# A change to a kernel

A Trainium2 kernel in Tile for eight cores. Each change is traced through the code before it is run; then its result is given, and at the end why.

## The inputs

From the reference program:

~~~python
kernel_name = 'mk_vit_tower_d1_tok_img512_r4_bef040'
~~~

The reference program's inputs, by name, type and shape, before any split over the cores:

~~~text
x: bfloat16 [128, 3, 224, 224]
L0_tok_W: bfloat16 [128, 2352]
L0_tok_b: bfloat16 [128]
L0_tok_class_token: bfloat16 [1, 128]
L0_tok_pos_embed: bfloat16 [65, 128]
L0_attn_W_ih: bfloat16 [512, 128]
L0_attn_W_hh: bfloat16 [512, 128]
L0_attn_b_ih: bfloat16 [512]
L0_attn_b_hh: bfloat16 [512]
L0_ffn_router_w: bfloat16 [16, 128]
L0_ffn_router_b: bfloat16 [16]
L0_ffn_w1: bfloat16 [16, 512, 128]
L0_ffn_b1: bfloat16 [16, 512]
L0_ffn_w2: bfloat16 [16, 128, 512]
L0_ffn_b2: bfloat16 [16, 128]
~~~

## The kernel

This version passes the check below. Parts that the changes do not touch are left out, as marked.

~~~python
import heapq
import numpy as np
import ml_dtypes
import concourse.bass as bass
import concourse.tile as tile
from concourse import mybir
from concourse.kernels.custom_comms.mesh import tile_mesh_allgather_device
FP32 = mybir.dt.float32
BF16 = mybir.dt.bfloat16
ALU = mybir.AluOpType
ACT = mybir.ActivationFunctionType
AX = mybir.AxisListType
ET = mybir.EngineType
GATES = (2, 1, 0, 3)
NB = 16
NE = 16
EPS = 1e-5
CAP = 48
RC = 1
GROUP8 = [list(range(8))]
def input_shard_spec():
    return {"x": (("core_a", "core_b", "hbm"), None, None, None)}
class Op:
    __slots__ = ("eng", "dur", "lat", "fn", "prio", "chain", "deps", "users", "ndep", "ready", "start", "idx", "expire")
class Planner:
    LAT = {"PE": 200, "ACT": 160, "DVE": 135, "POOL": 150, "DMA": 0}
    def __init__(self):
        self.ops = []
        self.last_w = {}
        self.readers = {}
    def op(self, eng, dur, fn, r=(), w=(), prio=0.0, chain=False, ready=0.0):
        o = Op()
        o.eng, o.dur, o.fn, o.prio, o.chain, o.ready = eng, dur, fn, prio, chain, ready
# ... lines 34 to 59 left out
        free = dict.fromkeys(engines, 0.0)
# ... lines 61 to 126 left out
def kernel(tc, ins, outs):
# ... lines 128 to 133 left out
    T, V, A, P = nc.tensor, nc.vector, nc.scalar, nc.gpsimd
    idn_np = np.zeros((128, 256), np.float32)
    idn_np[:, 0:128] = np.eye(128)
    idn_np[0:8, 128:256] = np.tile(np.eye(8), (1, 16))
# ... lines 138 to 151 left out
    with const as const, rowp as rowp, ps as ps:
        def st(shape, dt, name):
            return const.tile(shape, dt, name=name)
        def pt(shape, dt, name):
            return ps.tile(shape, dt, name=name)
# ... lines 157 to 160 left out
        nb = pt([128, 4, 128], FP32, "norm")
        def half(bank):
            return bank[:, 0:2, :].rearrange("p a b -> p (a b)").bitcast(BF16).rearrange("p (c k) -> p c k", c=4)
# ... lines 164 to 166 left out
        pc = [0]
        def prep_slot(full=False):
            pc[0] += 1
            if full:
                return full_banks[pc[0] % 5]
            return preps[pc[0] % 4]
        w1T = st([128, 64, 128], BF16, "w1T")
        idn = st([128, 256], BF16, "idn")
        ident = idn[:, 0:128]
# ... lines 176 to 193 left out
        w2T = [st([128, 4, 512], BF16, "w2T%d" % i) for i in range(4)]
# ... lines 195 to 199 left out
        def load(q, key, dst, src, ready):
            q.dma_start(out=dst, in_=src)
            pl.op("DMA", 0, None, w=[key], ready=ready)
        def load_x(r, ready):
            for c in range(3):
                load(
                    nc.sync,
                    "xt%d" % r,
                    xt[r][c * 28 : (c + 1) * 28, :, :],
                    x[:, c, r * 28 : (r + 1) * 28, :].rearrange("b p w -> p b w"),
                    ready,
                )
        w1v = w1.rearrange("e f d -> (e f) d")
        w2v = w2.rearrange("e d f -> (e d) f")
        def loadT(key, dst, src, ready):
            nc.sync.dma_start_transpose(out=dst, in_=src)
            pl.op("DMA", 0, None, w=[key], ready=ready)
        def load_w(k, ready):
            loadT("w1n%d" % k, w1n[k][:], w1v[2048 * k : 2048 * k + 2048, :], ready)
            loadT("w2T%d" % k, w2T[k][:], w2v[512 * k : 512 * k + 512, :], ready + 1800)
# ... lines 220 to 255 left out
        S = [st([128, 6, NB], FP32, "S%d" % i) for i in range(3)]
        V.memset(S[0][:], 0.0)
        PE1 = 66
        floor = [0.0]
        def pe_(n, fn, r, w, prio, chain=False, each=PE1):
            pl.op("PE", n * each, fn, r, w, prio, chain, floor[0])
        def dve(cols, fn, r, w, prio, chain=False):
            pl.op("DVE", (64 + cols) / 0.96, fn, r, w, prio, chain, floor[0])
        def act(cols, fn, r, w, prio, chain=False, src=61):
            pl.op("ACT", (src + cols) / 1.2, fn, r, w, prio, chain, floor[0])
        def pool(dur, fn, r, w, prio):
            pl.op("POOL", dur, fn, r, w, prio, False, floor[0])
        def f():
            T.matmul(prb[:, 0, :], warm[:], warm[:], start=True, stop=True, skip_group_check=True)
        pe_(1, f, [], ["warm"], -100, each=107)
        def keep_warm():
            T.matmul(prb[:, 0, :], warm[:], warm[:], start=False, stop=True, skip_group_check=True)
# ... lines 273 to 280 left out
        def gate_scale(src, skey, dst, dkey, sc, prio):
            for slot in range(4):
                def f(slot=slot):
                    k = sc * (0.5 if slot else 1.0)
                    A.activation(dst[:, slot, :], src[:, GATES[slot], :], ACT.Copy, scale=k)
                act(128, f, [skey], [dkey + str(slot)], prio)
        def prep_ih(prio):
            bank, bk = hp[1], "hp1"
            def f():
                T.matmul(bank[:].rearrange("p a b -> p (a b)"), hot, brow[32:34, :], start=True, stop=False)
            pe_(2, f, ["idn", "brow"], [bk], -6.5, each=160)
            def f():
                T.matmul(bank[:].rearrange("p a b -> p (a b)"), cent, wih_n[:, 0, :], start=False, stop=True)
            pe_(2, f, ["wih_n", "cst"], [bk], prio, each=135)
            gate_scale(bank, bk, wihT, "wihT", 1.0, prio)
        WT = st([84, 28, 128], BF16, "WT")
        def wt(k):
            pv, pk = prep_slot(True)
            pv = half(pv)
            on_act = k in (0, 3, 5)
            def f():
                for j in range(4):
                    T.transpose(pv[:, j, :], Wn[:, :, 4 * k + j], ident)
            pe_(4, f, ["Wn", "idn"], [pk], -7, each=75)
            def f():
                (A.copy if on_act else V.tensor_copy)(WT[:, 4 * k : 4 * k + 4, :], pv[0:84, :, :])
            (act if on_act else dve)(512 if on_act else 256, f, [pk], ["WT%d" % k], -7)
        for k in range(7):
            wt(k)
        prep_ih(-9)
        gate_scale(whh_n[:].rearrange("p o (g d) -> p (o g) d", g=4), "whh_n", whhT, "whhT", 0.5, -3)
        def pexp(lo, hi, prio):
            n = (hi - lo) * 128
            def f():
                T.matmul(nb[:, 0 : hi - lo, :], idn[0:8, 128:256], peq[0:8, lo:hi, :], start=True, stop=True)
            pe_(2 * (hi - lo), f, ["idn", "peq"], ["nb"], prio)
            def f():
                V.tensor_copy(perep[:, lo:hi, :], nb[:, 0 : hi - lo, :])
            dve(n, f, ["nb"], ["perep%d" % r for r in range(lo, hi)], prio)
        pexp(0, 1, -3)
        def ln_stats(src, skey, n, tag, key, prio):
# ... lines 322 to 325 left out
            def f():
                V.bn_stats(s6[:], src)
            dve(128, f, [skey], [key + "s6"], prio)
            def f():
                V.bn_aggr(mv[:], s6[:])
            dve(8, f, [key + "s6"], [key + "mv"], prio)
            def f():
                V.tensor_scalar(ve[:], mv[:, 1:2], EPS, None, ALU.add)
            dve(1, f, [key + "mv"], [key + "ve"], prio)
            def f():
                P.tensor_tensor(rs[:], ve[:], epc[:n], ALU.pow)
            pool(505, f, [key + "ve"], [key + "rs"], prio)
            return mv, rs
        tok_c = st([1, 128], FP32, "tok_c")
        def f():
            V.tensor_tensor(tok_c[:], clsrow[:], pe0[:], ALU.mult)
        dve(128, f, ["cls", "pe0"], ["tok_c"], -6)
        mvc, rsc = ln_stats(tok_c[:], "tok_c", 1, "c", "c", -6)
        lnc = st([1, 128], BF16, "lnc")
        V.memset(lnc[:], 1.0)
        def f():
            V.tensor_scalar(lnc[:, 0:127], tok_c[:, 0:127], mvc[:, 0:1], rsc[:], ALU.subtract, ALU.mult)
        dve(128, f, ["tok_c", "cmv", "crs"], ["lnc"], -6)
        lnTc = st([128, NB], BF16, "lnTc")
        def f():
            T.matmul(sm[:, 16:32], lnc[:], ones[:, 0:NB], start=True, stop=True)
        pe_(1, f, ["lnc"], ["nb"], -11)
        def f():
            V.tensor_copy(lnTc[:], sm[:, 16:32])
        dve(16, f, ["nb"], ["lnTc"], -6)
        def gates_bank(r, lnT, lkey, n, prio):
            b = r % 2
            def f():
                for g in range(4):
                    T.matmul(xg[b][:, g, 0:n], wihT[:, g, :], lnT, start=(g == 0), stop=(r < 0 and g == 3), skip_group_check=True)
            pe_(4, f, ["wihT0", "wihT1", "wihT2", "wihT3", lkey], ["xg%d" % b], prio)
        gates_bank(-1, lnTc[:], "lnTc", NB, -11)
# ... lines 363 to 367 left out
        def tokens(r, prio):
            xv = xt[r][:].rearrange("k b (q w) -> k (b q) w", w=28)
            bk = "xg%d" % (r % 2)
            tokmm = xg[r % 2][:, 0, :]
            tokT = xg[r % 2][:, 0, 0:64].bitcast(BF16)
            def f():
                T.matmul(tokmm, ones[:], btr[0:1, :], start=True, stop=False)
            pe_(1, f, ["bt"], [bk], prio, each=160)
            for w in range(28):
                def f(w=w):
                    T.matmul(tokmm, xv[..., w], WT[:, w, :], start=False, stop=(w == 27))
                gate = []
                if r > 1:
                    q = w // 8
                    gate = ["G%d_%d" % ((r - 1, q - 1) if q else (r - 2, 7))]
                pe_(1, f, ["xt%d" % r, "WT%d" % (w // 4)] + gate, [bk], prio)
            def f():
                V.tensor_tensor(tok[r][:], tokmm, perep[:, r, :], ALU.mult)
            dve(128, f, [bk, "perep%d" % r], ["tok%d" % r], prio)
            mv, rs = ln_stats(tok[r][:], "tok%d" % r, 128, "t%d" % (r % 2), "t%d" % (r % 2), prio)
            i = r % 2
            ln = lnb[i]
            def f():
                V.tensor_scalar(ln[:, 0:127], tok[r][:, 0:127], mv[:, 0:1], rs[:], ALU.subtract, ALU.mult)
            dve(180, f, ["tok%d" % r, "t%dmv" % i, "t%drs" % i], ["lnb%d" % i], prio)
            def f():
                T.transpose(tokT, ln[:], ident)
            pe_(1, f, ["lnb%d" % i], [bk], prio)
            def f():
                V.tensor_copy(lnT[i][:].rearrange("d (q b) -> d q b", q=8), tokT.rearrange("d (b q) -> d q b", q=8))
            dve(128, f, [bk], ["lnT%d" % i], prio)
            gates_bank(r, lnT[i][:], "lnT%d" % i, 128, prio)
        rws = st([16, 128], BF16, "rws")
        rwT = st([128, 16], BF16, "rwT")
        def prep_small(prio):
            pv, pk = prep_slot()
            def f():
                P.tensor_tensor(rws[:, 0:127], rwn[:, 0:127], rwn[:, 127:128].to_broadcast([16, 127]), ALU.subtract)
                P.tensor_copy(rws[:, 127:128], rbn[:])
            pool(500, f, ["rwn", "rbn"], ["rws"], prio)
            def f():
                T.transpose(pv[:, 0, 0:16], rws[:], ident[:16, :16])
            pe_(1, f, ["rws", "idn"], [pk], prio, each=30)
            def f():
                V.tensor_copy(rwT[:], pv[:, 0, 0:16])
            dve(16, f, [pk], ["rwT"], prio)
        banks5 = [(yps[0], "yp0"), (yps[1], "yp1"), (hp[0], "hp0"), (hp[1], "hp1")]
        def prep_expert(e, prio):
            s = slice(4 * e, 4 * e + 4)
            k = e // 4
            bank, bk = banks5[e % 4]
            def f():
                T.matmul(bank[:].rearrange("p a b -> p (a b)"), cent, w1n[k][:, 0, 512 * (e % 4) : 512 * (e % 4) + 512], start=True, stop=True)
            pe_(4, f, ["w1n%d" % k, "cst"], [bk], prio)
            if e % 4 < 3:
                def f():
                    A.copy(w1T[0:127, s, :], bank[0:127, :, :])
                act(512, f, [bk], ["w1T%d" % e], prio)
            else:
                for j in (0, 2):
                    def f(j=j):
                        V.tensor_copy(w1T[0:127, 4 * e + j : 4 * e + j + 2, :], bank[0:127, j : j + 2, :])
                    dve(256, f, [bk], ["w1T%d" % e], prio)
        Hc = st([128, NB], BF16, "Hc")
        Hrow = [st([128, 128], BF16, "Hrow%d" % r) for r in range(8)]
        pr = [st([128, 2, NB], FP32, "prod%d" % i) for i in range(2)]
        tct = [st([128, NB], FP32, "tct%d" % i) for i in range(2)]
        def hid(t):
            if t == 0:
                return Hc[:], "Hc"
            r, q = divmod(t - 1, 8)
            key = "H%d_%d" % (r, q)
            return Hrow[r][:, q::8], key
        def lstm_step(t):
            r, q = (-1, 0) if t == 0 else divmod(t - 1, 8)
# ... lines 443 to 448 left out
            if t > 0:
                hprev, hkey = hid(t - 1)
                def f():
                    for g in range(4):
                        T.matmul(bank[:, g, cols], whhT[:, g, :], hprev, start=False, stop=(g == 3), skip_group_check=True)
                pe_(4, f, [hkey, "whhT0", "whhT1", "whhT2", "whhT3"], [bkey], 0, True, each=27)
            hout, hk = hid(t)
            def f():
                A.activation(cur[:, 2:6, :], bank[:, :, cols], ACT.Tanh)
            act(64, f, [bkey], [ck + "g"], 0, True)
            p = pr[t % 2]
            def f():
                V.scalar_tensor_tensor(p[:], cur[:, 3:5, :], 1.0, cur[:, 1:3, :], ALU.add, ALU.mult)
            dve(32, f, [ck + "g", ck + "c"], ["pr%d" % (t % 2)], 0, True)
            def f():
                V.scalar_tensor_tensor(nxt[:, 1, :], p[:, 0, :], 0.5, p[:, 1, :], ALU.mult, ALU.add)
            dve(16, f, ["pr%d" % (t % 2)], [nk + "c"], 0, True)
            tc_ = tct[t % 2]
            def f():
                A.activation(tc_[:], nxt[:, 1, :], ACT.Tanh, scale=0.5)
            act(16, f, [nk + "c"], ["tct%d" % (t % 2)], 0, True, src=112)
            def f():
                V.scalar_tensor_tensor(hout, cur[:, 5, :], 1.0, tc_[:], ALU.add, ALU.mult)
            dve(16, f, [ck + "g", "tct%d" % (t % 2)], [hk, "G" + hk[1:]], 0, True)
        hps = [(hp[0], "hp0"), (hp[1], "hp1"), (prb, "prep")]
# ... lines 474 to 488 left out
        def bias_rows(prio):
            def f():
                P.tensor_copy(last[:], ident[:, 127:128].to_broadcast([128, 128]))
            pool(300, f, ["idn"], ["last"], prio)
            def f():
                T.matmul(nb[:, 0, 0:16], last[:], rwT[:], start=True, stop=True)
            pe_(1, f, ["rwT", "last"], ["nb"], prio)
            def f():
                V.tensor_copy(rbB[:], nb[:, 0, 0:16])
            dve(16, f, ["nb"], ["rbB"], prio)
        def norm(r, n, tok_, tkey, H, hkeys, prio, mid=None, bank=nb, nk="nb", post=None):
            nbh = bank[:, 0, :].bitcast(BF16)
# ... lines 501 to 508 left out
            def f():
                T.transpose(nH[:n, :], H, ident)
            pe_(1, f, hkeys, [nk], prio, each=pe1)
            def f():
                V.scalar_tensor_tensor(h1[:n], nH[:n, :], 0.5, tok_, ALU.mult, ALU.add)
            dve(128, f, [nk, tkey], [k + "h1"], prio)
            mv, rs = ln_stats(h1[:n], k + "h1", n, "f%d" % r, k, prio)
            whole = n == 128
            def normed(extra):
                def f():
                    V.tensor_scalar(ln[:, 0:127], h1[:n, 0:127], mv[:, 0:1], rs[:], ALU.subtract, ALU.mult)
                dve(180, f, [k + "h1", k + "mv", k + "rs"] + extra, [k + "ln"], prio)
            if r != 7:
                normed([])
            la, lk = (hcT[r % 2], "hcT%d" % (r % 2)) if whole else (lnA[i], "lnA%d" % i)
            if whole:
                def f():
                    V.tensor_scalar(hc[r % 2][:, 0:127], h1[:, 0:127], mv[:, 0:1], None, ALU.subtract)
                dve(128, f, [k + "h1", k + "mv"], ["hc%d" % (r % 2)], prio - 0.5)
            def f():
                src = hc[r % 2] if whole else ln
                T.transpose(nL[:, :n], src[:], ident[:n, :n])
            pe_(1, f, ["hc%d" % (r % 2)] if whole else [k + "ln"], [nk], prio, each=pe1)
            def f():
                V.tensor_copy(la[:, :n], nL[:, :n])
            dve(64, f, [nk], [lk], prio)
            def f():
                T.matmul(nR[:n, :], la[:, :n], rwT[:], start=True, stop=True)
            pe_(1, f, [lk, "rwT"], [nk], prio, each=pe1)
            lg, gk = nR, nk
            if whole:
                lg, gk = st([128, 16], FP32, "lg%d" % r), k + "lg"
                def f():
                    V.scalar_tensor_tensor(lg[:], nR[:n, :], rs[:], rbB[:], ALU.mult, ALU.add)
                dve(16, f, [nk, k + "rs", "rbB"], [gk], prio - 0.5)
            sel = st([n, 16], BF16, "sel%d" % r)
            m8 = st([n, 8], FP32, "m8%d" % r)
            ex = st([n, 16], FP32, "ex%d" % r)
            E = st([n, 16], FP32, "E%d" % r)
            sm_ = st([n, 1], FP32, "sm%d" % r)
            ri = st([n, 1], FP32, "ri%d" % r)
            gt = st([n, 16], FP32, "gt%d" % r)
            gates = st([n, 16], FP32, "gates%d" % r)
            gb = gbs[r % 2]
            gT = st([128, n], BF16, "gT%d" % r)
            def f():
                V.max(m8[:], lg[:n, :])
            dve(16, f, [gk], [k + "m8"], prio)
            def f():
                V.tensor_scalar(sel[:], lg[:n, :], m8[:, 1:2], None, ALU.is_ge)
            dve(16, f, [gk, k + "m8"], [k + "sel"], prio)
            def f():
                V.tensor_scalar(ex[:], lg[:n, :], m8[:, 0:1], None, ALU.subtract)
            dve(16, f, [gk, k + "m8"], [k + "ex"], prio)
            if r == 7:
                normed([k + "sel"])
            norm_keep[r] = {"ln": ln, "sel": sel, "gates": gates, "gt": gt, "ri": ri}
            if mid is not None:
                mid(norm_keep[r])
            th = st([n, 16], FP32, "th%d" % r)
            dn = st([n, 16], FP32, "dn%d" % r)
            def f():
                A.activation(th[:], ex[:], ACT.Tanh, scale=0.5)
            act(16, f, [k + "ex"], [k + "th"], prio, src=112)
            def f():
                V.tensor_scalar(dn[:], th[:], -1.0, 1.0, ALU.mult, ALU.add)
            dve(16, f, [k + "th"] + ["Pm1_1"] * (r == 7), [k + "dn"], prio)
            def f():
                V.reciprocal(dn[:], dn[:])
            dve(16, f, [], [k + "dn"], prio)
            def f():
                V.scalar_tensor_tensor(E[:], th[:], 1.0, dn[:], ALU.add, ALU.mult)
            dve(16, f, [k + "dn", k + "th"], [k + "E"], prio)
            def f():
                V.reduce_sum(sm_[:], E[:], AX.X)
            dve(16, f, [k + "E"], [k + "sm"], prio)
            def f():
                V.reciprocal(ri[:], sm_[:])
            dve(10, f, [k + "sm"], [k + "ri"], prio)
            def f():
                V.tensor_tensor(gt[:], sel[:], E[:], ALU.mult)
            dve(16, f, [k + "E", k + "sel"], [k + "gt"], prio)
            def f():
                V.tensor_scalar(gates[:], gt[:], ri[:], None, ALU.mult)
            dve(40, f, [k + "gt", k + "ri"], [k + "gates"], prio)
            if post is not None:
                post(norm_keep[r])
            def f():
                V.tensor_scalar(gb[:n, 0:16], gt[:], ri[:], None, ALU.mult)
            dve(40, f, [k + "gt", k + "ri"], ["gb%d" % (r % 2)], prio)
            def f():
                T.transpose(nG[:, :n], gb[:n, :], ident[:n, :n])
            pe_(1, f, ["gb%d" % (r % 2)], [nk], prio, each=pe1)
            def f():
                V.tensor_copy(gT[:], nG[:, :n])
            dve(128, f, [nk], [k + "gT"], prio)
            def f():
                T.matmul(nY[:n, :], gT[:], b2s[:], start=True, stop=True)
            pe_(1, f, [k + "gT", "b2s"], [nk], prio, each=pe1)
            def f():
                V.tensor_tensor(acc[:n], nY[:n, :], h1[:n], ALU.add)
            dve(128, f, [nk, k + "h1"], ["acc%d" % i], prio)
            return gates
        uc = [0]
        late = []
        C8 = 8 * CAP
        H8 = C8 + 8
        NCH = 16 * CAP // 128
        HCH = NCH // 2
        rk = [st([128, 16], BF16, "rk%d" % i) for i in range(2)]
        Pm = [st([128, 2, CAP, 8], BF16, "Pm%d" % i) for i in range(2)]
        Gm = [st([128, 2, CAP, 8], BF16, "Gm%d" % i) for i in range(2)]
        laG = [st([128, 16 * (CAP + 1)], BF16, "laG%d" % i) for i in range(2)]
        GT = [st([128, NCH, 128], BF16, "GT%d" % i) for i in range(2)]
        yTs = [st([128, 16 * (CAP + 1)], BF16, "yTs%d" % i) for i in range(2)]
        ys = [st([128, NCH, 128], BF16, "ys%d" % i) for i in range(2)]
        last_banks = [(hp[0], "hp0"), (hp[1], "hp1"), (xg[0], "xg0"), (xg[1], "xg1")]
        pe_keys = ["hp0", "hp1", "xg0"]
        pe_banks = [b[:, 0, 0:64].bitcast(BF16) for b in (hp[0], hp[1], xg[0])]
        def flat(bank):
            return bank[:].rearrange("p a b -> p (a b)")
        def chunks(bank, n):
            return bank[:, 0:3, :].rearrange("p a b -> p (a b)").bitcast(BF16)[:, 0 : 128 * n].rearrange("p (c k) -> p c k", c=n)
        def gather(r, mine, every=None, q=nc.sync):
            if every is None:
                every = rowp.tile([128, 8, 128], BF16, name="every")
            with tc.collective(replica_groups=GROUP8, shared_outs=[every[:]], sems=1) as cc:
                (recv,) = cc.sems
                cc.remote_dma_broadcast_einops(every[:], mine[:], remote_sem=recv, repeat="R (b q) f -> S (R b) q f", sizes={"b": NB})
                cc.wait_inc(recv, 16, acquire=[every[:]])
            q.dma_start(out=out[:, 1 + 8 * r : 9 + 8 * r, :], in_=every[:, :, 0:128])
        mineF = st([128, 144], BF16, "mineF")
        everyF = st([128, 8, 144], BF16, "everyF")
        def mi(r):
            return r % 3
        def send(r, mine, prio):
            def f():
                if r == 6:
                    gather(r, mineF, everyF)
                else:
                    gather(r, mine)
            pool(500 if r < 6 else 1900, f, ["mine%d" % mi(r)] + ["fmine"] * (r == 6), ["fall"] * (r == 6), prio)
        def ffn_sparse(r, prio):
            np_ = -60 + r
            n = 128
            SL = CAP + 1 if r == RC else CAP
            W8 = 8 * SL
            rb_, rbk = nb, "nb"
            kb, kbk = (xg[0], "xg0") if r == 7 else (nb, "nb")
            k, z = "n%d" % r, r % 2
            def route(nk):
                if r == 7:
                    late[0](["hcT1"])
                def f():
                    T.matmul(kb[:n, 0, 16:32], pos[:n, 0:n], nk["sel"][:], start=True, stop=True)
                pe_(1, f, [k + "sel", "pos"], [kbk], np_, each=30)
                def f():
                    V.scalar_tensor_tensor(rk[z][:n], kb[:n, 0, 16:32], 1.0, nk["sel"][:], ALU.add, ALU.mult)
                dve(16, f, [kbk, k + "sel"], ["rk%d" % z], np_)
                if r == 7:
                    late[1](["rk%d" % z])
                for j in range(2):
                    def f(j=j):
                        V.tensor_tensor(
                            Pm[z][:, j, :, :],
                            pos[:, 128:].rearrange("p (s e) -> p s e", e=8),
                            rk[z][:, None, 8 * j : 8 * j + 8].to_broadcast([128, CAP, 8]),
                            ALU.is_equal,
                        )
                    dve(4 * CAP, f, ["rk%d" % z, "pos"], ["Pm%d_%d" % (z, j)], np_)
                for j in range(2):
                    bank, bk = (hps if r < 7 else last_banks)[2 * (r == 7) + j]
                    def f(j=j, bank=bank):
                        T.matmul(flat(bank)[:, 0:C8], nk["ln"][:], Pm[z][:, j, :, :].rearrange("p a b -> p (a b)"), start=True, stop=True)
                    pe_(3, f, [k + "ln", "Pm%d_%d" % (z, j)], [bk] + ["warm"] * (r == 7), prio)
                    for q in range(2 if r == 7 and j == 0 else 0):
                        def f(q=q, bank=bank):
                            g8 = [t.rearrange("p (s e) -> p s e", e=8)[:, :, 4 * q : 4 * q + 4] for t in (laG[z][:, 0:C8], flat(bank)[:, 0:C8])]
                            A.copy(*g8)
                        act(C8 / 2, f, [bk], ["laG%d_0" % z] if q else ["laG%d_0a" % z], prio)
                    def f(j=j, bank=bank):
                        A.copy(laG[z][:, H8 * j : H8 * j + C8], flat(bank)[:, 0:C8])
                    if r < 7 or j:
                        act(C8, f, [bk], ["laG%d_%d" % (z, j)], prio)
                    if r == RC:
                        def f(j=j):
                            P.tensor_copy(laG[z][:, H8 * j + C8 : H8 * j + H8], lnA[8][:, 0:1].to_broadcast([128, 8]))
                        pool(150, f, ["lnA8"], ["laG%d_%d" % (z, j)], prio)
                def f():
                    V.tensor_tensor(rkmax[:n], rkmax[:n], rk[z][:n], ALU.max)
                dve(16, f, ["rk%d" % z], ["rkmax"], np_ if r == 7 else prio + 8)
                if r == 7:
                    overflow_flag(np_)
                    late[2](["Pm%d_1" % z])
                    late[3](["", "Pm%d_1" % z])
            gates = norm(r, n, tok[r][:n], "tok%d" % r, Hrow[r][:], ["H%d_%d" % (r, q) for q in range(8)], np_, route, rb_, rbk)
            for j in range(2):
                def f(j=j, E=V if r == 7 else P):
                    E.tensor_tensor(
                        Gm[z][:, j, :, :],
                        Pm[z][:, j, :, :],
                        gates[:, None, 8 * j : 8 * j + 8].to_broadcast([128, CAP, 8]),
                        ALU.mult,
                    )
                if r == 7:
                    dve(C8, f, [k + "gates", "Pm%d_%d" % (z, j)], ["Gm%d_%d" % (z, j)], np_)
                else:
                    pool(900, f, [k + "gates", "Pm%d_%d" % (z, j)], ["Gm%d_%d" % (z, j)], np_)
            for m in range(8):
                u = uc[0]
                uc[0] += 1
                pu = prio + 1 + m / 2
                bank, hk = (hps[:2] if r < 7 else last_banks)[u % (2 if r < 7 else 4)]
                hb, bk = hbuf[m % 3], "hb%d" % (m % 3)
                yb, yk = yps[m // 4], "yp%d" % (m // 4)
                hv = hb[:].rearrange("p a b -> p (a b)")
                for i in range(2):
                    e = 2 * m + i
                    def f(e=e, i=i, bank=bank):
                        for c in range(4):
                            o = (4 * i + c) * SL
                            T.matmul(flat(bank)[:, o : o + SL], w1T[:, 4 * e + c, :], laG[z][:, H8 * (e // 8) + e % 8 : H8 * (e // 8) + W8 : 8], start=True, stop=True, skip_group_check=True)
                    pe_(4, f, ["w1T%d" % e, "b1row", "laG%d_%d" % (z, m // 4) + "a" * (r == 7 and m < 2)], [hk], prio + 1 + 0.3 * m if r == 7 else pu, each=28)
                def f(bank=bank, hv=hv):
                    A.activation(hv[:, 0:W8], flat(bank)[:, 0:W8], ACT.Gelu)
                act(C8, f, [hk], [bk], pu)
                for i in range(2):
                    e = 2 * m + i
                    def f(e=e, i=i, hv=hv, yb=yb):
                        y = flat(yb)[:, e % 8 : W8 : 8]
                        for c in range(4):
                            o = (4 * i + c) * SL
                            T.matmul(y, w2T[e // 4][:, c, 128 * (e % 4) : 128 * (e % 4) + 128], hv[:, o : o + SL], start=(c == 0), stop=(c == 3), skip_group_check=True)
                    pe_(4, f, ["w2T%d" % (e // 4), bk], [yk], pu + 0.1, each=28)
                def turn_gates(extra, m=m, pu=pu, bk=bk):
                    for g in (() if m != (4 if r < 7 else 7) else (0,) if r < 7 else (0, 1)):
                        tb, tk = (yps[0], "yp0") if r < 7 else (prb, "warm") if g == 0 else (nb, "nb")
                        pv6 = chunks(tb, NCH)
                        o = HCH * g
                        gv = Gm[z][:].rearrange("p j a b -> p (j a b)")
                        cs = range(NCH) if r < 7 else range(o, o + HCH)
                        gk = ["Gm%d_0" % z, "Gm%d_1" % z] if r < 7 else ["Gm%d_%d" % (z, g), bk]
                        by_act = r == 6 or (r == 7 and g == 1)
                        def f(pv6=pv6, gv=gv, cs=cs, o=o):
                            for c in cs:
                                T.transpose(pv6[:, c - o, 0:n], gv[:n, 128 * c : 128 * c + 128], ident[:n, :n])
                        pe_(len(cs), f, gk + extra, [tk], pu + 0.15)
                        def f(pv6=pv6, cs=cs, o=o, by_act=by_act):
                            (A.copy if by_act else V.tensor_copy)(GT[z][:, cs[0] : cs[-1] + 1, 0:n], pv6[:, cs[0] - o : cs[-1] + 1 - o, 0:n])
                        (act if by_act else dve)(128 * len(cs) if by_act else 64 * len(cs), f, [tk], ["GT%d" % z if r < 7 else "GT7_%d" % g], pu + (0.25 if r == 7 and g else 0.15))
                if r == 6 and m == 4:
                    late.append(turn_gates)
                else:
                    turn_gates([])
                if m == 4 and r == 7:
                    overflow_read(np_)
                if m == 7 and r == 7:
                    pv = chunks(yb, HCH)
                    for c in range(HCH):
                        wk = "yT7_%d" % c
                        lo = H8 + 128 * c
                        def f(c=c, lo=lo, yb=yb):
                            A.copy(yTs[z][:, lo : lo + 128], flat(yb)[:, 128 * c : 128 * c + 128])
                        act(128, f, [yk], [wk], pu + 0.2)
                    for c in range(HCH):
                        wk = "yT7_%d" % c
                        lo = H8 + 128 * c
                        def f(c=c, lo=lo):
                            T.transpose(pe_banks[c], yTs[z][:, lo : lo + 128], ident)
                        pe_(1, f, [wk], [pe_keys[c]], pu + 0.2)
                        def f(c=c):
                            V.tensor_copy(ys[z][:, HCH + c, :], pe_banks[c])
                        dve(64, f, [pe_keys[c]], ["ys7_%d" % c], pu + 0.2)
                elif m % 4 == 3:
                    j = m // 4
                    on_act = r == 6
                    pv = chunks(yb, HCH)
                    def f(j=j, yb=yb, cp=V.tensor_copy if r == 7 else A.copy):
                        cp(yTs[z][:, H8 * j : H8 * j + W8], flat(yb)[:, 0:W8])
                    (dve if r == 7 else act)(C8, f, [yk], ["yTs%d_%d" % (z, j)], pu + 0.2)
                    def turn(extra, j=j, pv=pv, on_act=on_act, yk=yk, pu=pu):
                        def f(j=j, pv=pv):
                            for c in range(HCH):
                                T.transpose(pv[:, c, :], yTs[z][:, H8 * j + 128 * c : H8 * j + 128 * c + 128], ident)
                        pe_(HCH, f, ["yTs%d_%d" % (z, j)] + extra, [yk], pu + 0.2)
                        def f(j=j, pv=pv, on_act=on_act):
                            (A.copy if on_act else V.tensor_copy)(ys[z][:, HCH * j : HCH * j + HCH, :], pv[:, 0:HCH, :])
                        (act if on_act else dve)(C8 if on_act else C8 / 2, f, [yk], ["ys%d_%d" % (z, j)], pu + 0.2)
                    if r == 6 and j == 1:
                        late.append(turn)
                    else:
                        turn([])
            cv, cvk = (flat(yps[1])[:, 256:384], "yp1") if r < 7 else (flat(yps[0])[:, 256:384], "yp0")
            for c in range(HCH) if r == 7 else ():
                if c == 0:
                    def f():
                        for q in range(HCH):
                            T.matmul(cv[:n], GT[z][:, q, 0:n], ys[z][:, q, :], start=(q == 0), stop=False, skip_group_check=True)
                    pe_(HCH, f, ["GT7_0", "ys%d_0" % z, "yT7_2"], [cvk], prio + 6)
                def f(c=c):
                    q = HCH + c
                    T.matmul(cv[:n], GT[z][:, q, 0:n], ys[z][:, q, :], start=False, stop=(q == NCH - 1), skip_group_check=True)
                pe_(1, f, ["GT7_1", "ys7_%d" % c], [cvk], prio + 6)
            mine = mines[mi(r)] if r != 6 else mineF[:, 0:128]
            def combine(extra):
                for j in range(2) if r < 7 else ():
                    def f(j=j):
                        for c in range(HCH * j, HCH * j + HCH):
                            T.matmul(cv[:n], GT[z][:, c, 0:n], ys[z][:, c, :], start=(c == 0), stop=(c == NCH - 1), skip_group_check=True)
                    pe_(HCH, f, ["GT%d" % z, "ys%d_%d" % (z, j)] + extra[:1], [cvk], prio + (8.5 if extra else 6))
            def finish(extra):
                def f():
                    V.tensor_tensor(mine[:n], cv[:n], accs[r][:n], ALU.add)
                dve(128, f, [cvk, "acc%d" % r] + extra[1:], ["mine%d" % mi(r)], -60 if extra else prio + 6)
                send(r, mine, prio + 7)
            if r == 6:
                late.extend([combine, finish])
            else:
                combine([])
                finish([])
            if r == RC:
                class_out(z, prio + 6)
        Gc = st([128, 16], FP32, "Gc")
        yg = st([128, 2, 8], FP32, "yg")
        yc = st([128, 1], FP32, "yc")
        ycb = st([128, 1], BF16, "ycb")
        resc = st([1, 128], BF16, "resc")
        rc = st([128, 128], BF16, "rc")
        def class_gates(prio):
            def f():
                T.matmul(nb[:, 1, 0:16], onef[:], norm_keep[8]["gates"][:], start=True, stop=True, skip_group_check=True)
            pe_(2, f, ["n8gates"], ["nb"], prio, each=150)
            def f():
                V.tensor_copy(Gc[:], nb[:, 1, 0:16])
            dve(16, f, ["nb"], ["Gc"], prio)
        def class_out(z, prio):
            def f():
                V.tensor_tensor(yg[:], yTs[z][:].rearrange("p (j s) -> p j s", j=2)[:, :, C8 : C8 + 8], Gc[:].rearrange("p (j e) -> p j e", j=2), ALU.mult)
            dve(16, f, ["yTs%d_0" % z, "yTs%d_1" % z, "Gc"], ["yg"], prio)
            def f():
                V.reduce_sum(yc[:], yg[:].rearrange("p j e -> p (j e)"), AX.X)
            dve(16, f, ["yg"], ["yc"], prio)
            def f():
                V.tensor_copy(ycb[:], yc[:])
            dve(1, f, ["yc"], ["ycb"], prio)
            cp = flat(yps[1])[:, 384:512]
            def f():
                T.matmul(cp[0:1, :], ycb[:], ident, start=True, stop=True, skip_group_check=True)
            pe_(2, f, ["ycb"], ["yp1"], prio, each=150)
            def f():
                V.tensor_tensor(resc[:], cp[0:1, :], accs[8][0:1, :], ALU.add)
            dve(128, f, ["yp1", "acc8"], ["resc"], prio)
            def f():
                T.matmul(cp, ones[:], resc[:], start=True, stop=True, skip_group_check=True)
            pe_(2, f, ["resc"], ["yp1"], prio, each=150)
            def f():
                V.tensor_copy(rc[:], cp)
            dve(128, f, ["yp1"], ["rc"], prio)
            def f():
                nc.sync.dma_start(out=out[:, 0, :], in_=rc[:])
# ... lines 869 to 872 left out
        def overflow_flag(prio):
            def f():
                V.tensor_scalar(fcmp[:], rkmax[:], CAP + 0.5, None, ALU.is_gt)
            dve(16, f, ["rkmax"], ["fcmp"], prio)
            def f():
                T.matmul(nb[:, 0, 32:48], sq1[:], fcmp[:], start=True, stop=True)
            pe_(1, f, ["fcmp"], ["nb"], prio, each=30)
            def f():
                V.tensor_copy(mineF[:, 128:144], nb[:, 0, 32:48])
            dve(16, f, ["nb"], ["fmine"], prio)
        def overflow_read(prio):
            def f():
                T.matmul(nb[:, 0, 0:16], sq1[:], everyF[:, 0, 128:144], start=True, stop=True)
            pe_(1, f, ["fall"], ["nb"], prio, each=30)
            def f():
                V.tensor_reduce(fmax[:], nb[:, 0, 0:16], AX.X, ALU.max)
            dve(16, f, ["nb"], ["fmax"], prio)
            def f():
                V.tensor_scalar(fint[:], fmax[:], 1.0, None, ALU.min)
            dve(1, f, ["fmax"], ["fint"], prio)
        def ffn_again():
            n_over = nc.values_load(fint[0:1, 0:1], min_val=0, max_val=128)
            with tc.If(n_over > 0, preferred_fallthrough_block=False):
                for r in range(8):
                    mine = mines[r % 3]
                    turned = nb[:, 0, 0:64].bitcast(BF16)
                    T.transpose(turned, norm_keep[r]["ln"][:], ident)
                    V.tensor_copy(lnA[r][:], turned)
                    for e in range(NE):
                        u = r * NE + e
                        hpt, hb, y = hps[u % 3][0], hbuf[u % 3], yps[u % 2][:, 0, :]
                        for c in range(4):
                            T.matmul(hpt[:, c, :], w1T[:, 4 * e + c, :], lnA[r][:, :], start=True, stop=True, skip_group_check=True)
                        A.activation(hb[:, :, :], hpt[:, :, :], ACT.Gelu)
                        for c in range(4):
                            T.matmul(y, hb[:, c, :], w2T[e // 4][:, c, 128 * (e % 4) : 128 * (e % 4) + 128], start=(c == 0), stop=(c == 3), skip_group_check=True)
                        dst = mine if e == NE - 1 else accs[r]
                        V.scalar_tensor_tensor(dst[:], y, norm_keep[r]["gates"][:, e : e + 1], accs[r][:], ALU.mult, ALU.add)
                    gather(r, mine, q=nc.gpsimd)
        lstm_step(0)
# ... lines 913 to 919 left out
        for r in range(8):
            if r == 0:
                tokens(1, 2)
            for q in range(8):
                lstm_step(1 + 8 * r + q)
                for _ in range(12 if r < 2 else 6):
                    pe_(1, keep_warm, ["G%d_%d" % (r, q)], ["warm"], 1e6)
                    pl.ops[-1].expire = sum(o.chain for o in pl.ops) + 9
                for _ in range(20 if r == 7 and q == 7 else 0):
                    pe_(1, keep_warm, ["G7_7"], ["warm"], 1e6)
                if q == 4 and 0 < r < 7:
                    tokens(r + 1, r - 200)
            if r == 0:
# ... lines 933 to 939 left out
        with tc.manual_schedule(engines={ET.PE, ET.Activation, ET.DVE, ET.Pool}):
            for o in order:
                if o.fn is not None:
                    o.fn()
        ffn_again()
~~~

## The check

Each version is built for the chip and then run in the instruction-level simulator with its race detector on. The run must end, and the outputs must be finite and agree with the reference within bounds. A version can fail by a data race, a semaphore race, a deadlock, NaN or inf, wrong values, a read of memory that it has not written, or a refusal by the build. The simulator fills memory that was never written with NaN and refuses most reads of bytes that still belong to an earlier tile. Tile gives a tile its slot at its first write; tiles of one tag take their slots in the order in which the code first writes them, while other ready work may be reordered; a deadlock over slots is found when the kernel is built.

## Change 1, to the kernel above

~~~diff
--- before.py
+++ after.py
@@ -619,6 +619,8 @@
         Pm = [st([128, 2, CAP, 8], BF16, "Pm%d" % i) for i in range(2)]
         Gm = [st([128, 2, CAP, 8], BF16, "Gm%d" % i) for i in range(2)]
         laG = [st([128, 16 * (CAP + 1)], BF16, "laG%d" % i) for i in range(2)]
+        GX = st([128, 6, 128], BF16, "GX")
+        yx = st([128, 6, 128], BF16, "yx")
         GT = [st([128, NCH, 128], BF16, "GT%d" % i) for i in range(2)]
         yTs = [st([128, 16 * (CAP + 1)], BF16, "yTs%d" % i) for i in range(2)]
         ys = [st([128, NCH, 128], BF16, "ys%d" % i) for i in range(2)]
@@ -734,14 +736,37 @@
                 act(C8, f, [hk], [bk], pu)
                 for i in range(2):
                     e = 2 * m + i
-                    def f(e=e, i=i, hv=hv, yb=yb):
+                    direct, dk = last_banks[m - 6] if r == 7 and m > 5 else (None, yk)
+                    def f(e=e, i=i, hv=hv, yb=yb, direct=direct):
+                        if direct is not None:
+                            for c in range(4):
+                                o = (4 * i + c) * SL
+                                T.matmul(flat(direct)[:CAP, 128 * i : 128 * i + 128], hv[:, o : o + SL], w2T[e // 4][:, c, 128 * (e % 4) : 128 * (e % 4) + 128], start=(c == 0), stop=(c == 3), skip_group_check=True)
+                            return
                         y = flat(yb)[:, e % 8 : W8 : 8]
                         for c in range(4):
                             o = (4 * i + c) * SL
                             T.matmul(y, w2T[e // 4][:, c, 128 * (e % 4) : 128 * (e % 4) + 128], hv[:, o : o + SL], start=(c == 0), stop=(c == 3), skip_group_check=True)
-                    pe_(4, f, ["w2T%d" % (e // 4), bk], [yk], pu + 0.1, each=28)
+                    pe_(4, f, ["w2T%d" % (e // 4), bk], [dk], pu + 0.1, each=28 if direct is None else 66)
+                def last_gates(pu):
+                    pv6 = chunks(nb, 6)
+                    g1 = Gm[z][:, 1, :, :]
+                    def f():
+                        for c in range(2):
+                            T.transpose(pv6[: 2 * CAP, c, :], g1[:, CAP // 2 * c : CAP // 2 * c + CAP // 2, 0:4], ident)
+                        for d in range(4):
+                            T.transpose(pv6[:CAP, 2 + d, :], g1[:, :, 4 + d], ident)
+                    pe_(6, f, ["Gm%d_1" % z], ["nb"], pu + 0.15)
+                    def f():
+                        A.copy(GX[: 2 * CAP, 0:2, :], pv6[: 2 * CAP, 0:2, :])
+                    act(256, f, ["nb"], ["GX0"], pu + 0.65)
+                    def f():
+                        A.copy(GX[:CAP, 2:6, :], pv6[:CAP, 2:6, :])
+                    act(512, f, ["nb"], ["GX1"], pu + 0.66)
                 def turn_gates(extra, m=m, pu=pu, bk=bk):
-                    for g in (() if m != (4 if r < 7 else 7) else (0,) if r < 7 else (0, 1)):
+                    if r == 7 and m == 6:
+                        last_gates(pu)
+                    for g in (() if m != (4 if r < 7 else 7) else (0,)):
                         tb, tk = (yps[0], "yp0") if r < 7 else (prb, "warm") if g == 0 else (nb, "nb")
                         pv6 = chunks(tb, NCH)
                         o = HCH * g
@@ -762,23 +787,23 @@
                     turn_gates([])
                 if m == 4 and r == 7:
                     overflow_read(np_)
-                if m == 7 and r == 7:
-                    pv = chunks(yb, HCH)
-                    for c in range(HCH):
-                        wk = "yT7_%d" % c
-                        lo = H8 + 128 * c
-                        def f(c=c, lo=lo, yb=yb):
-                            A.copy(yTs[z][:, lo : lo + 128], flat(yb)[:, 128 * c : 128 * c + 128])
-                        act(128, f, [yk], [wk], pu + 0.2)
-                    for c in range(HCH):
-                        wk = "yT7_%d" % c
-                        lo = H8 + 128 * c
-                        def f(c=c, lo=lo):
-                            T.transpose(pe_banks[c], yTs[z][:, lo : lo + 128], ident)
-                        pe_(1, f, [wk], [pe_keys[c]], pu + 0.2)
-                        def f(c=c):
-                            V.tensor_copy(ys[z][:, HCH + c, :], pe_banks[c])
-                        dve(64, f, [pe_keys[c]], ["ys7_%d" % c], pu + 0.2)
+                if m == 5 and r == 7:
+                    pv = chunks(yb, HCH if HCH > 1 else 2)
+                    def f(yb=yb):
+                        V.tensor_copy(yTs[z][:, H8 : H8 + 4 * CAP].rearrange("p (s e) -> p s e", e=4), flat(yb)[:, 0:W8].rearrange("p (s e) -> p s e", e=8)[:, :, 0:4])
+                    dve(4 * CAP, f, [yk], ["yT7"], pu + 0.2)
+                    def f(pv=pv):
+                        for c in range(2):
+                            lo = H8 + 2 * CAP * c
+                            T.transpose(pv[: 2 * CAP, c, :], yTs[z][:, lo : lo + 2 * CAP], ident)
+                    pe_(2, f, ["yT7"], [yk], pu + 0.2)
+                    def f(pv=pv):
+                        V.tensor_copy(yx[: 2 * CAP, 0:2, :], pv[: 2 * CAP, 0:2, :])
+                    dve(128, f, [yk], ["yx0"], pu + 0.2)
+                if m > 5 and r == 7:
+                    def f(m=m, direct=direct):
+                        V.tensor_copy(yx[:CAP, 2 * m - 10 : 2 * m - 8, :], flat(direct)[:CAP, 0:256].rearrange("p (a b) -> p a b", a=2))
+                    dve(256, f, [dk], ["yx%d" % (m - 5)], pu + 0.2)
                 elif m % 4 == 3:
                     j = m // 4
                     on_act = r == 6
@@ -799,16 +824,17 @@
                     else:
                         turn([])
             cv, cvk = (flat(yps[1])[:, 256:384], "yp1") if r < 7 else (flat(yps[0])[:, 256:384], "yp0")
-            for c in range(HCH) if r == 7 else ():
-                if c == 0:
-                    def f():
-                        for q in range(HCH):
-                            T.matmul(cv[:n], GT[z][:, q, 0:n], ys[z][:, q, :], start=(q == 0), stop=False, skip_group_check=True)
-                    pe_(HCH, f, ["GT7_0", "ys%d_0" % z, "yT7_2"], [cvk], prio + 6)
-                def f(c=c):
-                    q = HCH + c
-                    T.matmul(cv[:n], GT[z][:, q, 0:n], ys[z][:, q, :], start=False, stop=(q == NCH - 1), skip_group_check=True)
-                pe_(1, f, ["GT7_1", "ys7_%d" % c], [cvk], prio + 6)
+            if r == 7:
+                def f():
+                    for q in range(HCH):
+                        T.matmul(cv[:n], GT[z][:, q, 0:n], ys[z][:, q, :], start=(q == 0), stop=False, skip_group_check=True)
+                pe_(HCH, f, ["GT7_0", "ys%d_0" % z], [cvk], prio + 6)
+                for g in range(3):
+                    def f(g=g):
+                        for q in range(2 * g, 2 * g + 2):
+                            w = CAP if g else 2 * CAP
+                            T.matmul(cv[:n], GX[:w, q, 0:n], yx[:w, q, :], start=False, stop=(q == 5), skip_group_check=True)
+                    pe_(2, f, ["GX1" if g else "GX0", "yx%d" % g], [cvk], prio + 6)
             mine = mines[mi(r)] if r != 6 else mineF[:, 0:128]
             def combine(extra):
                 for j in range(2) if r < 7 else ():
~~~

### Trace

1. The diff, hunk by hunk.
- Two new SBUF tiles, `GX` and `yx`, each [128, 6, 128] bf16.
- Second matmul at r = 7, m = 6 and 7: goes to `last_banks[m - 6]`, which is hp0 or hp1, rows 0:48, columns 128i.., with operands swapped.
- New `last_gates`: six transposes into `nb`, two ACT copies into `GX`. It is called at m = 6, and the g = 1 half of `turn_gates` is dropped.
- The r = 7, m = 7 block (`yT7_c`, `pe_banks`) goes. At m = 5 comes copy, two transposes and copy into `yx[:96, 0:2]`; at m = 6, 7 a copy of the direct bank into `yx[:48, 2:6]`.
- r = 7 combine: `GT` for q = 0..2, then three pairs from `GX` and `yx`.

2. Space. 6·128·2 = 1536 bytes per tile, 3072 bytes per partition for both. The total cannot be formed from the printed lines, and the growth is small.

3. Branches of the loop over m. Does m = 3 at r = 7 still reach its block? The new `if m > 5 and r == 7` has the old `elif m % 4 == 3` attached. For r = 7, m = 3 takes the elif (j = 0, writes `yTs1_0`, `ys1_0`), m = 5 takes only the new m == 5 block, and m = 6 and 7 take the direct copy. For r < 7, m = 3 and 7 take the elif. `turn_gates` at r < 7 runs only for m = 4 with (0,); at r = 7 for m = 7 with g = 0. The `late` list still receives turn_gates, turn, combine, finish at r = 6, so indices 0..3 hold.

4. Direct matmul shapes. `T.matmul(flat(direct)[:CAP, 128*i : 128*i+128], hv[:, o : o + SL], w2T[...])`: at r = 7 SL = 48, so the stationary operand is [128, 48], the moving one [128, 128], and the output [48, 128] fp32 in columns 0:128 or 128:256. The product is sum over f of hv[f, slot]·w2T[f, d], the same sum transposed; `ffn_again` uses this orientation. Two expert groups share one bank: does the second `start` damage the first? The first group's four matmuls finish before it in one closure. The Trainium skill's PSUM page says that `first_mm` clears bits and not data, and nothing accumulates onto columns 0:128 afterwards.

5. Bank reuse. uc at r = 7 starts at 56, and 56 % 4 = 0, so the hidden banks are: m = 4 hp0, m = 5 hp1, m = 6 xg0, m = 7 xg1. The direct writes at m = 6 go to hp0 and at m = 7 to hp1. Could m = 6 overwrite hidden values before Gelu of m = 4 reads hp0? The Gelu op reads key `hp0`, and the direct op writes `dk` = `hp0`, declared later; for m = 7 the pair is `hp1`. The planner's edge-building is partly left out, but the key names match on both sides. The semaphores come from the emitted order, so an access with the right key is also ordered on the chip.

6. Index match for experts 8..11. `last_gates` transposes `g1[:, 24c : 24c+24, 0:4]`, so row (s − 24c)·4 + e of chunk c holds slot s, expert 8 + e. The y side: `flat(yb)[:, 0:W8]` viewed as (48, 8) and cut to e 0:4 goes to `yTs[z][:, 392:584]` as (s e), then columns 392 + 96c.. are transposed into row (s − 24c)·4 + e. Last trip: c = 1, s = 47, e = 3 gives row 95 on both sides. The tile has 784 columns, so 584 is inside.

7. Index match for experts 12..15. `GX` chunk 2 + d holds expert 12 + d by slot. m = 6 writes `yx[:48, 2:4]` and m = 7 writes 4:6, with i selecting expert 2m + i: m = 7, i = 1 is expert 15, chunk 5, and d = 3 gives chunk 5. Combine takes w = 96 for q = 0, 1 and 48 for q = 2..5.

8. Unwritten reads. Are any rows beyond those written read? `pv6[:96, 0:2]` and `pv6[:48, 2:6]` are written by the six transposes before the copies of exactly those rows. `yx[:96, 0:2]` comes from `pv[:96, 0:2]`. The yT7 copy reads only columns e = 0..3 of yp1, which m = 4 and 5 write at `e % 8 : W8 : 8`. Nothing reads columns 4..7, which hold old data. `chunks(yb, 3)` is 384 bf16 wide, and c = 0, 1 fit; `chunks(nb, 6)` is 768 bf16 in three 128-column fp32 groups.

9. `nb` sharing. `norm` for r = 7 uses `nb` for nG and nY, and `overflow_read` at m = 4 writes `nb[:, 0, 0:16]`. `last_gates` is declared at m = 6 and writes key `nb`, after the readers of `nb` that write `fmax` and `acc7`. Both GX copies read key `nb`, and no planned op writes `nb` after them. The transposes need `Gm1_1`, which is listed.

10. The combine. `cv` sits in yps[0] columns 256:384, key `yp0`. The removed `yT7_2` wait: did it protect memory? It named yTs columns that this matmul does not read; the real inputs `GT7_0` and `ys1_0` remain listed, and `ys1_0`'s drain of yp0 carries key `yp0`. start is at q = 0, stop at q = 5, and all four ops write `yp0`, so declared order holds. Keys GX0/yx0, GX1/yx1 and GX1/yx2 each have their writer: yx1 from m = 6, yx2 from m = 7.

11. Operand legality. The transpose input `g1[:, 24c:24c+24, 0:4]` has two free dims, 24 step 8 and 4 step 1, 96 elements. Would the build refuse it? The SBUF page of the Trainium skill gives an operand `step_elem`/`num_elem` pairs in up to 4-D patterns, with partitions from dim 0, and this one keeps that. Whether a shape test in the builder wants two dims is not shown. The outputs are bf16 PSUM runs of 128 elements at even offsets, the form in which that skill's transpose rule puts each element at its own address. ScalarE and VectorE may read bf16 from PSUM.

12. Weighing. The indices agree, every row read is written, and each bank reuse has a key on both sides. The riskiest new access is the direct write into hp0/hp1, closed by `dk` matching the Gelu's `hk`. The remaining doubt is the two-free-dim transpose operand at build time, with space behind it. The forecast is a pass.

Verdict before the run: it passes the check (chance of passing: 75 in 100).

### Result

The version was refused by the build.

~~~text
AssertionError: matmul: the stationary operand (lhsT) lowers to [[768, 128], [8, 24], [1, 4]], which must be a [K, M] pattern with exactly one free dimension (got 3 dims including the partition dim); slice or rearrange lhsT so its free dims merge (the compiler back end: "RHS AP can only have one free dimension")
~~~

## Trying a fix

Step 11 of the trace left this operand in doubt. The message's `[768, 128]` is the partition dim of `Gm1`, and `[8, 24], [1, 4]` are `CAP // 2` slots and four experts, which cannot merge because 8 is not 4. A repair needs 96 evenly spaced columns; a packed copy supplies them and keeps the row order.

~~~diff
--- before.py
+++ after.py
@@ -622,4 +622,5 @@
         GX = st([128, 6, 128], BF16, "GX")
         yx = st([128, 6, 128], BF16, "yx")
+        G4 = st([128, 4 * CAP], BF16, "G4")
         GT = [st([128, NCH, 128], BF16, "GT%d" % i) for i in range(2)]
         yTs = [st([128, 16 * (CAP + 1)], BF16, "yTs%d" % i) for i in range(2)]
@@ -753,9 +754,12 @@
                     g1 = Gm[z][:, 1, :, :]
                     def f():
+                        V.tensor_copy(G4[:].rearrange("p (s e) -> p s e", e=4), g1[:, :, 0:4])
+                    dve(4 * CAP, f, ["Gm%d_1" % z], ["G4"], np_)
+                    def f():
                         for c in range(2):
-                            T.transpose(pv6[: 2 * CAP, c, :], g1[:, CAP // 2 * c : CAP // 2 * c + CAP // 2, 0:4], ident)
+                            T.transpose(pv6[: 2 * CAP, c, :], G4[:, 2 * CAP * c : 2 * CAP * c + 2 * CAP], ident)
                         for d in range(4):
                             T.transpose(pv6[:CAP, 2 + d, :], g1[:, :, 4 + d], ident)
-                    pe_(6, f, ["Gm%d_1" % z], ["nb"], pu + 0.15)
+                    pe_(6, f, ["Gm%d_1" % z, "G4"], ["nb"], pu + 0.15)
                     def f():
                         A.copy(GX[: 2 * CAP, 0:2, :], pv6[: 2 * CAP, 0:2, :])
~~~

Each of the two transposes now reads 96 adjacent columns of `G4`, a single free dim, and row (s - 24c)·4 + e is unchanged. The other four transposes already have one free dim, step 8. The keys `Gm1_1` and `G4` order the copy between the gates product and the transposes. The new tile takes 384 bytes per partition, against a total that the printed lines do not give. A later refusal or a race hidden by this one stays possible, but a pass is likelier. Chance of passing: 77 in 100.

The patched version passed the check.

The run confirms that the builder accepts the 96-column slices of `G4`, and the outputs then agree with the reference; the patched version was not run on a chip. The patch cures the fault for the check. The direct writes, `GX` and `yx` all stay. It gives up 384 bytes per partition and adds one VectorE copy ahead of the transposes. The other four transposes passed as written, so no other place needs mending.

## Why change 1 failed

The builder lowers a transpose to a matmul with the data as lhsT, and lhsT may have one free dimension. That rule comes from the message. These two free dims, of 24 and 4 elements, would merge only where the outer step equals the inner count times the inner step. Before the change, `turn_gates` transposed 128 adjacent columns of the flattened `Gm`, and the block at m = 7 transposed 128 adjacent columns of `yTs`, so each operand was one run.

On a chip. The build refuses this version, so no program exists and nothing reaches a chip.

The trace in hindsight. Step 11 worked out the right pattern and asked whether the build would refuse it, then let the SBUF page's general 4-D operand form outweigh the doubt. That form was assumed to hold for a stationary operand. The printed code gave a warning: `turn_gates` transposes `gv[:n, 128 * c : 128 * c + 128]` after flattening `Gm`, and other transposes take a single run or a single stride, such as `Wn[:, :, 4 * k + j]`. That suggests the limit; it does not state it.

Step 6 is right about the row order. The patched version keeps that order and gathers the four experts into adjacent columns first. Step 10 is right that the matmul does not read the yTs columns named by `yT7_2`. The removed key only delayed the start on `cv`, which lies in yp0, until the third copy out of yp1, and the patched version passed with the same combine.

To carry over. When a change transposes or loads as weights a slice of a tile with several free dims, write the slice's [step, count] pairs and check that the free dims merge into one, since outside `DoubleRow` this builder accepts only one for lhsT.
